# A change to a kernel

A Trainium2 kernel in raw Bass. Each change is traced through the code before it is run; then its result is given, and at the end why.

## The inputs

From the reference program:

~~~python
kernel_name = 'mk_gnn_resnorm_d4_gnn_r32_4f6c92'
~~~

The reference program's inputs, by name, type and shape:

~~~text
x: float32 [50000, 128]
src: int32 [25000]
dst: int32 [25000]
edge_attr_64: float32 [25000, 64]
L0_gnn_W1: float32 [128, 64]
L0_gnn_al1: float32 [4, 16]
L0_gnn_ar1: float32 [4, 16]
L0_gnn_b1: float32 [64]
L0_gnn_W2: float32 [64, 128]
L0_gnn_al2: float32 [1, 128]
L0_gnn_ar2: float32 [1, 128]
L0_gnn_b2: float32 [128]
L1_gnn_W: float32 [128, 128]
L1_gnn_b: float32 [128]
L2_gnn_W1: float32 [192, 128]
L2_gnn_b1: float32 [128]
L2_gnn_W2: float32 [128, 128]
L2_gnn_b2: float32 [128]
L2_gnn_Wm: float32 [128, 128]
L2_gnn_bm: float32 [128]
L2_gnn_Wx: float32 [128, 128]
L2_gnn_bx: float32 [128]
L2_gnn_Ws: float32 [128, 128]
L2_gnn_bs: float32 [128]
L3_gnn_W: float32 [128, 128]
L3_gnn_att: float32 [1, 256]
L3_gnn_bias: float32 [128]
~~~

## The kernel

This version passes the check below. Parts that the changes do not touch are left out, as marked.

~~~python
from contextlib import ExitStack
import concourse.bass as bass
from concourse import mybir
F32 = mybir.dt.float32
BF16 = mybir.dt.bfloat16
I32 = mybir.dt.int32
U32 = mybir.dt.uint32
U8 = mybir.dt.uint8
ALU = mybir.AluOpType
ACT = mybir.ActivationFunctionType
X = mybir.AxisListType.X
P = 128
N, E, F = 50000, 25000, 128
HEADS, HID = 4, 16
HF = HEADS * HID
FW = HF + HEADS
PW = FW + HEADS
HW = HF + 1
EF = 64
GT = 4
GE = GT * P
NG = -(-E // GE)
NT = NG * GT
# ... lines 24 to 26 left out
RING = 4
# ... lines 28 to 42 left out
def program(nc, x, src, dst, ea, W1, al1, ar1, b1, W2, al2, ar2, b2, L1W, L1b,
            M1, m1, M2, m2, Mm, bm, Mx, bx, Ms, bs, W3, att, b4, out):
    def dram(name, shape, dt=F32):
        return nc.dram_tensor(name, shape, dt, kind="Internal").ap()
    hidden_t = dram("hidden_t", (N, HW))
    x1_t = dram("x1_t", (N, F))
    x3_t = dram("x3_t", (N, F))
# ... lines 50 to 55 left out
    with ExitStack() as ctx:
        def sb(name, shape, dt=F32):
            return ctx.enter_context(nc.sbuf_tensor(name, shape, dt))
# ... lines 59 to 62 left out
        before = sb("before", [P, NQ])
        after = sb("after", [P, NQ])
# ... lines 65 to 86 left out
        b1c = sb("b1c", [HF, 4])
# ... lines 88 to 91 left out
        hcol = sb("hcol", [HF, P])
        hconst = sb("hconst", [P, DK, HW])
# ... lines 94 to 110 left out
        endd = sb("endd", [P, 2])
        cont = sb("cont", [P, EP], U8)
        idx = sb("idx", [P, 4, NT + 8], I32)
# ... lines 114 to 120 stand in the diff
            return big[:, start * GE:start * GE + n]
        bload = part(0, 2 * F).rearrange("p (n f) -> p n f", f=F)
        alb = part(1, 2 * F).rearrange("p (n f) -> p n f", f=F)
        e_src, e_dst, e_prev, e_next = (part(2 + n, CH).bitcast(I32) for n in range(4))
# ... lines 125 to 134 left out
        ring = sb("ring", [P, RING, 2, GT, F])
        ringf = ring[:, :, :, :, :].rearrange("p r a t f -> p r a (t f)")
        outr = sb("outr", [P, RING, GT, F])
        outf = outr[:, :, :, :].rearrange("p r t f -> p r (t f)")
# ... lines 139 to 151 left out
        wide = [blocks[n].rearrange("p (h c) -> p h c", h=HEADS) for n in (0, 1, 2, 9, 4, 5, 6)]
# ... lines 153 to 173 left out
        alpha = sb("alpha", [P, NT, HEADS])
        own = sb("own", [P, NT])
        carry = sb("carry", [P, 4, HEADS])
# ... lines 177 to 183 left out
        def S(name):
            return sem_of(shared(name)[0])
        SHARED = {
            "in": (4, {"a": 2 * GT * 16, "c": GT * 16, "e": GT * 16, "g": GT * 16}),
# ... lines 188 to 194 stand in the diff
            "z": (1, {"d": 1, "e": 1, "f": 1, "h": 1}),
            "din": (4, {"n": 32, "m": 32}),
            "var": (1, {"d": 1, "e": 1, "f": 1, "h": 1}),
# ... lines 198 to 204 left out
        def shared(name):
            tag, _, kind = name.partition("_")
            slot = kind[-1] if kind[-1:].isdigit() else ""
            kind = kind[:-1] if slot else kind
# ... lines 209 to 215 stand in the diff
                    return "g_" + kind + slot, start
                start += per * uses
        def wait(eng, name, n):
            sem_name, start = shared(name)
            eng.wait_ge(sem_of(sem_name), n + start)
            if eng is nc.sync and not isinstance(n, int):
                pause(eng)
        def pause(eng):
            pass
        phases = {}
        def arrive(eng):
            phases[eng] = phases.get(eng, 0) + 1
            eng.drain().then_inc(phase, 1)
        def barrier(eng):
            arrive(eng)
            eng.wait_ge(phase, 5 * phases[eng])
        def groups(eng, step):
            for g in range(NG):
                step(g // RING, g % RING)
        def pipeline(eng, stages, between=()):
            least, most = min(lag for lag, _ in stages), max(lag for lag, _ in stages)
            parts = len(between)
            ends = {RING * (1 + (BODIES - 1) * (n + 1) // parts): between[n] for n in range(parts)}
            for g in range(least, NG + most):
                if g in ends:
                    ends[g]()
                for lag, stage in stages:
                    if 0 <= g - lag < NG:
                        stage((g - lag) // RING, (g - lag) % RING)
        def count(eng, name, i, j, lag=0, per=1):
            n = RING * i + j + 1 - lag
            if isinstance(n, int) and n <= 0:
                return
            wait(eng, name, n * per)
        def slot_done(eng, name, i, j, per, lag=0):
            n = i + 1 - lag
            if isinstance(n, int) and n <= 0:
                return
            wait(eng, f"{name}{j}", n * per)
        class Chain:
            def __init__(self, eng, name):
                self.eng, self.sem, self.n, self.base, self.per = eng, S(name), 0, 0, None
# ... lines 258 to 268 left out
            def hold(self):
                self.eng.wait_ge(self.sem, self.base + self.n)
# ... lines 271 to 273 left out
        def four(g):
            return bass.ds(g * GT, GT)
# ... lines 276 to 281 left out
        def prep_sync(sp):
# ... lines 283 to 309 left out
            for to, frm in edges:
                sp.dma_start(to, frm).then_inc(S("edges"), 16)
            for to, frm in loads:
                sp.dma_start(to, frm).then_inc(w, 16)
# ... lines 314 to 332 left out
        def prep_tensor(pe):
# ... lines 334 to 343 left out
            for m in range(6):
                if m % 2 == 0 and m:
                    pe.wait_ge(S("torow"), m)
# ... lines 347 to 350 left out
            pe.wait_ge(S("torow"), 6)
# ... lines 352 to 368 left out
            nc.tensor.matmul(bank[4][:, 0:HW], hcol[:], W2x[:, 0:HW], start=True, stop=True).then_inc(S("hrow0"), 1)
        rowsrc = [cv[:, 0, :], cv[:, 2, :], cv[:, 3, :], cv[:, 4, :], last, cv[:, 5, :]]
        raw4 = [msg[:, 0, n, :] for n in range(4)]
        def prep_vector(v):
# ... lines 373 to 398 left out
            for to, frm in ((penf, keepf), (penb, keepb), (headp, head), (tailp, tail)):
                c.do(v.tensor_scalar(to[:], frm[:], -1.0, BIG, ALU.add, ALU.mult))
# ... lines 401 to 424 left out
            for m in range(6):
                v.wait_ge(S("rowps"), m + 1)
                to = idx[:, m, GT:GT + NT] if m < 4 else (lastR if m == 4 else invR)[:, :]
                to = to.rearrange("p (q r) -> p r q", r=2)
# ... lines 429 to 435 stand in the diff
            for n, to in ((0, W1x[:, HF:FW]), (1, W1r[:])):
                c.link(v.tensor_tensor(tmpw[:, 0:HF], W1x[:, 0:HF], alb[:, 0, n * HF:(n + 1) * HF], ALU.mult))
                c.link(v.tensor_reduce(to, tmpw[:, 0:HF].rearrange("p (h d) -> p h d", h=HEADS), X, ALU.add))
            c.do(v.tensor_copy(W2x[:, 0:HF], ident[0:HF, 0:HF]))
            for n in range(2):
                c.link(v.tensor_tensor(tmpw[0:HF, :], W2_s[0:HF, :], hT[0:HF, 0, n, 0:F], ALU.mult))
                c.link(v.tensor_reduce(W2x[:, HF + n:HF + n + 1], tmpw[0:HF, :], X, ALU.add))
# ... lines 443 to 476 left out
            v.tensor_scalar(hcol[:], ones[0:HF, :], b1c[:, 3:4], None, ALU.mult).then_inc(S("hcol"), 1)
            v.wait_ge(S("hrow0"), 1)
            for n in range(DK):
                c.do(v.tensor_copy(hconst[:, n, :], bank[4][:, 0:HW]))
            c.hold()
        def prep_scalar(a):
# ... lines 483 to 515 stand in the diff
                s = j % 2
                count(v, tag + "_z", i, j)
                for k in range(GT):
                    ins = v.bn_stats(stats[:, k, :], z[:, s, k, :])
                ins.then_inc(S(tag + "_bn"), 1)
            return stage
        def norm_var(v, tag):
            def stage(i, j):
                count(v, tag + "_bn", i, j)
                pause(v)
# ... lines 526 to 529 left out
        def norm_rate(v, tag):
            def stage(i, j):
                count(v, tag + "_sd", i, j)
                count(v, tag + "_row", i, j, 2)
                v.reciprocal(rn[:, j % 2, :, 0], sd[:, 0:GT]).then_inc(S(tag + "_rc"), 1)
            return stage
# ... lines 536 to 542 left out
        def norm_mask(v):
            def stage(i, j):
                s = j % 2
                count(v, "e_rm", i, j)
                v.tensor_tensor(rn[:, s], rn[:, s], lastR[:, four(RING * i + j)].unsqueeze(2).to_broadcast([P, GT, 2]),
# ... lines 548 to 552 left out
        def norm_apply(frm, to, sc):
            for k in range(GT):
                ins = nc.scalar.activation(to[:, k, :], frm[:, k, :], ACT.Identity,
# ... lines 556 to 558 left out
        def softmax_tensor(pe, turn, nh, lg, work, spread):
            ee, fs, bs_ = work[3], work[4], work[5]
            fm, bm_ = work[1], work[2]
            if spread is not None:
                kind = spread[0]
# ... lines 564 to 594 left out
        def softmax_vector(v, turn, nh, work, spread, guard, to):
# ... lines 596 to 607 left out
            if spread is not None:
                kind = spread[0]
# ... lines 610 to 683 left out
        def is_last(i):
            return isinstance(i, int) and i == BODIES
        def dense_load(sp, tag, i, j):
            if not is_last(i):
                sp.dma_start(xin[j], xmain[:, bass.ds((RING * i + j) * DK, DK), :]).then_inc(S(f"{tag}_din{j}"), 32)
# ... lines 689 to 697 left out
        def stat_turn(i, j):
            wait(nc.tensor, f"n_din{j}", 32 * (i + 1))
# ... lines 700 to 715 left out
        def statistics(v):
            def stage(i, j):
                s = j % 2
                cols = bass.ds((RING * i + j) * DK, DK)
                wait(v, f"n_din{j}", 32 * (i + 1))
                count(v, "n_moments", i, j, 1)
                for k in range(DK):
                    ins = v.bn_stats(stats[:, k, :], xin[j][:, k, :])
                ins.then_inc(S("n_seen"), 1)
                count(v, "n_cross", i, j, 2)
                for k in range(DP, DK):
                    for n in range(4):
                        at = (k - DP) * 4 + n
                        ins = v.tensor_tensor_reduce(waste[at // DK][:, at % DK, :], xin[j][:, k, :], biasc[:, n, :],
                                                     1.0 / F, 0.0, ALU.mult, ALU.add, dotv[:, s, k - DP, n:n + 1])
                ins.then_inc(S("n_dotv"), 1)
                count(v, "n_dmm", i, j)
                pause(v)
                v.tensor_copy(cross[:, bass.ds((RING * i + j) * DK, DP), :],
                              bank[4 + s][:, 0:4 * DP].rearrange("p (k n) -> p k n", n=4)).then_inc(S("n_dots"), 1)
                count(v, "n_dotv", i, j)
                pause(v)
                v.tensor_copy(cross[:, bass.ds((RING * i + j) * DK + DP, DK - DP), :], dotv[:, s]) \
                    .then_inc(S("n_cross"), 1)
                count(v, "n_seen", i, j)
                count(v, "n_stat", i, j, 2)
                pause(v)
                for k in range(DK):
                    ins = v.bn_aggr(mv[:, s, k, :], stats[:, k, :])
                ins.then_inc(S("n_moments"), 1)
                count(v, "n_moments", i, j)
                pause(v)
                v.tensor_copy(stat[:, cols, :], mv[:, s]).then_inc(S("n_stat"), 1)
            return stage
        def rates_vector(v):
            c = Chain(v, "rates_dve")
            var, w, r, root = temps
            def layer(n):
                def step():
                    c.hold()
                    c.link(v.scalar_tensor_tensor(var, cross[:, :, n], 2.0, w if n else stat[:, :, 1],
                                                  ALU.mult, ALU.add))
                    v.tensor_scalar(var, var, BB[:, 5 * n:5 * n + 1], None, ALU.add).then_inc(S("rates_var"), 1)
                    v.wait_ge(S("rates_root"), n + 1)
                    here = (rates[:, 0, :], r, rates[:, 3, :], rate4)[n]
                    c.link(v.reciprocal(here, rates[:, 2, :] if n == 1 else root))
                    for m in range(n + 1, 4):
                        c.do(v.scalar_tensor_tensor(cross[:, :, m], cross[:, :, m], BB[:, 4 * n + m:4 * n + m + 1],
                                                    here, ALU.add, ALU.mult))
                    if n < 3:
                        c.link(v.tensor_tensor(w, here, here, ALU.mult))
                        c.do(v.tensor_tensor(w, w, var, ALU.mult))
                    if n == 0:
                        c.do(v.scalar_tensor_tensor(rates[:, 1, :], stat[:, :, 0], -1.0, here, ALU.mult, ALU.mult))
                    if n == 2:
                        c.do(v.tensor_tensor(here, here, r, ALU.mult))
                    c.hold()
                return step
            return [layer(n) for n in range(4)]
        def rates_scalar(a):
            var, root = temps[0], temps[3]
            def layer(n):
                def step():
                    a.wait_ge(S("rates_var"), n + 1)
                    if n == 2:
                        a.wait_ge(S("rates_root"), 2)
                    nc.scalar.activation(rates[:, 2, :] if n == 1 else root, var, ACT.Sqrt, bias=epsc[:]) \
                        .then_inc(S("rates_root"), 1)
# ... lines 784 to 790 left out
        def last_sync(sp, tag):
            def load(i, j):
                count(sp, tag + "_y", i, j, RING)
                main, tail_too = last_columns(x3_t, i, j, tag)
                done = S(f"{tag}_in{j}")
                if tail_too:
                    sp.dma_start(ring[:, j, 1, 0:DTAIL, :], main).then_inc(done, 16)
                    sp.dma_start(ring[0:NTAIL, j, 1, DTAIL, :], x3_t[NJ * P:N, :]).then_inc(done, 16)
                else:
                    sp.dma_start(ring[:, j, 1, :, :], main).then_inc(done, 32)
            def store(i, j):
                count(sp, tag + "_y", i, j)
                main, tail_too = last_columns(out, i, j, tag)
                done = S(f"{tag}_out{j}")
                if tail_too:
                    sp.dma_start(main, y4[j][:, 0:DTAIL, :]).then_inc(done, 16)
                    sp.dma_start(out[NJ * P:N, :], y4[j][0:NTAIL, DTAIL, :]).then_inc(done, 16)
                else:
                    sp.dma_start(main, y4[j]).then_inc(done, 32)
            return load, store
        def last_ended(sp, tag):
            for j in range(RING):
                wait(sp, f"{tag}_out{j}", 32 * (BODIES + (j == 0)))
        def last_sum(v, tag):
            def stage(i, j):
                count(v, tag + "_y", i, j, RING)
                pause(v)
                start = (RING * i + j) * DH + (NG * DH if tag == "q" else 0)
                v.tensor_copy(rate[:, j, 0, 0:DH], rate4[:, bass.ds(start, DH)]).then_inc(S(tag + "_rate"), 1)
                wait(v, f"{tag}_in{j}", 32 * (i + 1))
                v.tensor_tensor(ring[:, j, 1], ring[:, j, 1], biasc[:, 3:4, :].to_broadcast([P, DH, F]), ALU.add) \
                    .then_inc(S(tag + "_s"), 1)
            return stage
        def last_rows(a, tag):
            def stage(i, j):
# ... lines 826 to 828 left out
                for k in range(DH):
                    ins = nc.scalar.activation(y4[j][:, k, :], ring[:, j, 1, k, :], ACT.Copy,
                                               scale=rate[:, j, 0, k:k + 1])
                ins.then_inc(S(tag + "_y"), 1)
            return stage
        def a_pool(pool):
# ... lines 835 to 845 stand in the diff
                if not is_last(i):
                    sp.dma_start(main[:, bass.ds((RING * i + j) * DK, DK), :], hconst[:]).then_inc(S("hfill"), 16)
                else:
                    sp.dma_start(main[:, NJ - DLAST:NJ, :], hconst[:, 0:DLAST, :]).then_inc(S("hfill"), 16)
                    sp.dma_start(hidden_t[NJ * P:N, :], hconst[0:NTAIL, 0, :]).then_inc(S("hfill"), 16)
            pipeline(sp, [(0, stat_load(sp)), (1, fill)])
            sp.wait_ge(S("cont_in"), 16)
            sp.wait_ge(S("hfill"), 16 * (NG + 1))
        def a_tensor(pe):
            def turn(i, j):
                wait(pe, f"a_in{j}", (i + 1) * 2 * GT * 16)
                count(pe, "a_xT", i, j, 1)
                for n in range(2):
                    for c in range(GT):
                        ins = nc.tensor.transpose(bank[2 + n][:, c * P:(c + 1) * P], ring[:, j, n, c, :], ident[:])
# ... lines 861 to 870 left out
            pipeline(pe, [(-1, stat_turn), (0, turn), (-1, stat_products), (0, project)])
        def a_scalar(a):
            def columns(i, j):
                s = j % 2
                slot_done(a, "a_in", i, j, 2 * GT * 16)
                a.dma_start(edge_row(xd_e, RING * i + j), ringf[:, j, 1, :]).then_inc(S(f"a_out{j}"), 16)
                count(a, "a_tr", i, j)
                count(a, "a_mm", i, j, 2)
                for n in range(2):
                    ins = nc.scalar.activation(xT[:, s, n, :], bank[2 + n][:], ACT.Copy)
                ins.then_inc(S("a_xT"), 1)
            def feats(i, j):
                s = j % 2
                count(a, "a_mm", i, j)
                pause(a)
                o = bank[6 + s][:, 0:GT * PW].rearrange("p (c f) -> p c f", f=PW)
                nc.scalar.activation(feat[:, four(RING * i + j), :], o[:, :, 0:FW], ACT.Copy)
                nc.scalar.activation(alpha[:, four(RING * i + j), :], o[:, :, FW:PW], ACT.Copy) \
                    .then_inc(S("a_feat"), 1)
            pipeline(a, [(-1, stat_columns), (0, columns), (0, feats)])
# ... lines 891 to 900 stand in the diff
            return t[bass.ds(g, 1)].rearrange("a p f -> (a p) f")
        def weigh(v, i, j, frm, width, heads, rev=False):
            s = j % 2
            g = RING * i + j
            if rev:
                g = NG - 1 - g
            if frm is None:
                slot_done(v, "h_xs", i, j, 16)
                pause(v)
                rowsv = ring[:, j, 0, :, 0:width]
            else:
                rowsv = frm[:, four(g), 0:width]
            o = msg[:, s, :, 0:width]
            if heads > 1:
                d = width // heads
                return v.tensor_tensor(o.rearrange("p t (h d) -> p t h d", h=heads),
                                       rowsv.rearrange("p t (h d) -> p t h d", h=heads),
                                       alpha[:, four(g), 0:heads].unsqueeze(3).to_broadcast([P, GT, heads, d]),
                                       ALU.mult)
            return v.tensor_tensor(o, rowsv, alpha[:, four(g), 0:1].to_broadcast([P, GT, width]), ALU.mult)
        def next_of(i, j):
            return (i, j + 1) if j + 1 < RING else (i + 1, 0)
        def scan_sum(v, tag, i, j, width, src_ap, dst_t, rev=False, op=None, c=None):
            s = j % 2
            g = RING * i + j
            m = cont[0:width, bass.ds(g * GE, GE)]
            o = dst_t[0:width, s, :]
            start = isinstance(i, int) and i == 0 and j == 0
            ini = 0.0 if start else (dst_t[0:width, 1 - s, 0:1] if rev else dst_t[0:width, 1 - s, GE - 1:GE])
            if rev:
                o, src_ap = o[:, ::-1], src_ap[:, ::-1]
            return v.tensor_tensor_scan(o, m, src_ap, ini, ALU.mult, ALU.add)
        def weighing(v, tag, frm, width, heads, rev=False):
            def stage(i, j):
                count(v, tag + "_tr", i, j, 2)
                pause(v)
                weigh(v, i, j, frm, width, heads, rev).then_inc(S(tag + "_msg"), 1)
            return stage
        def scanning(v, tag, width, rev=False):
            def stage(i, j):
                s = j % 2
                count(v, tag + "_tr", i, j)
                if not (isinstance(i, int) and i == 0 and j == 0):
                    count(v, tag + "_scan", i, j, 1)
                count(v, tag + "_mm", i, j, 2)
# ... lines 946 to 969 stand in the diff
                s = j % 2
                count(pe, tag + "_msg", i, j)
                count(pe, tag + "_scan", i, j, 2)
                pause(pe)
                for c in range(GT):
                    ins = nc.tensor.transpose(bank[s][0:width, c * P:(c + 1) * P], msg[:, s, c, 0:width], ident[:])
                ins.then_inc(S(tag + "_tr"), 1)
            return stage
        def b_tensor(pe):
            def project(i, j):
# ... lines 980 to 982 left out
                for c in range(GT):
                    ins = nc.tensor.matmul(bank[2 + s][:, c * (HF + 2):(c + 1) * (HF + 2)],
                                           hT[0:HF, s, 2, c * P:(c + 1) * P], W2x[:], start=True, stop=True)
                ins.then_inc(S("b_mm"), 1)
            pipeline(pe, [(0, turning(pe, "b", HF)), (1, project)])
        def b_scalar(a):
            def expo(i, j):
                s = j % 2
                count(a, "b_min", i, j)
                nc.scalar.activation(hT[0:HF, s, 1, :], hT[0:HF, s, 1, :], ACT.Exp).then_inc(S("b_exp"), 1)
            def rows(i, j):
                s = j % 2
                count(a, "b_mm", i, j)
                slot_done(a, "b_sc", i, j, GT * 16, 1)
                ps = bank[2 + s][:, 0:GT * (HF + 2)].rearrange("p (c f) -> p c f", f=HF + 2)
                nc.scalar.activation(outr[:, j, :, 0:HW], ps[:, :, 0:HW], ACT.Copy).then_inc(S("b_row"), 1)
                nc.scalar.activation(own[:, four(RING * i + j)], ps[:, :, HW], ACT.Copy).then_inc(S("b_er"), 1)
            pipeline(a, [(0, expo), (1, rows)], rates_scalar(a))
# ... lines 1001 to 1024 stand in the diff
                v.tensor_copy(rate[:, j], rates[:, :, bass.ds((RING * i + j) * DK, DK)]).then_inc(S("m_rate"), 1)
                wait(v, f"m_din{j}", 32 * (i + 1))
                v.tensor_tensor(xin[j], xin[j], spread_bias(0), ALU.add).then_inc(S("m_s1"), 1)
            def middle_sum(i, j):
# ... lines 1029 to 1038 left out
            def middle_rows(i, j):
                s = j % 2
                uses = 2 * i + j // 2
                if not (isinstance(uses, int) and uses == 0):
                    wait(v, f"m_y3_out{s}", 32 * uses)
                count(v, "m_s3", i, j)
# ... lines 1045 to 1051 stand in the diff
            def load(i, j):
                count(sp, "m_y1", i, j, RING)
                dense_load(sp, "m", i, j)
            def store(n, name):
                def stage(i, j):
# ... lines 1057 to 1060 left out
                    done = S(f"m_{name}_out{s}")
                    if not is_last(i):
                        sp.dma_start(mains[n][:, bass.ds((RING * i + j) * DK, DK), :], y[n][s]).then_inc(done, 32)
                    else:
                        sp.dma_start(mains[n][:, NJ - DLAST:NJ, :], y[n][s][:, 0:DLAST, :]).then_inc(done, 16)
                        sp.dma_start(tables[n][NJ * P:N, :], y[n][s][0:NTAIL, DLAST, :]).then_inc(done, 16)
                return stage
            pipeline(sp, [(0, load), (3, store(0, "y1")), (4, store(1, "y3"))])
            for name in ("y1", "y3"):
                for s in range(2):
                    wait(sp, f"m_{name}_out{s}", 32 * len(range(s, NG, 2)))
        def c_scalar(a):
            def copy(i, j):
                slot_done(a, "c_in", i, j, GT * 16)
                pause(a)
                nc.scalar.activation(feat[:, four(RING * i + j), 0:HF], ring[:, j, 0, :, 0:HF], ACT.Copy)
                nc.scalar.activation(logit[:, four(RING * i + j), 0], ring[:, j, 0, :, HF], ACT.Copy) \
                    .then_inc(S("c_copy"), 1)
            def stored(name, i, j):
                uses = 2 * i + j // 2
                if not (isinstance(uses, int) and uses == 0):
                    wait(a, f"m_{name}_out{j % 2}", 32 * uses)
# ... lines 1083 to 1091 left out
            def middle_rows(i, j):
                stored("y3", i, j)
                count(a, "m_s3", i, j)
                for k in range(DH):
                    ins = nc.scalar.activation(y[1][j % 2][:, k, :], s23[:, k, :], ACT.Copy,
# ... lines 1097 to 1109 stand in the diff
                wait(v, f"{tag}_ld{s}", 16 * (2 * i + j // 2 + 1))
                count(v, tag + "_row", i, j, 2)
                v.tensor_tensor(z[:, s], bank[2 + s][:].rearrange("p (t f) -> p t f", f=F), xload[:, s], ALU.add) \
# ... lines 1113 to 1119 stand in the diff
                s = j % 2
                count(pe, tag + "_scan", i, j)
                count(pe, tag + "_z", i, j, 2)
                if b:
                    nc.tensor.matmul(bank[2 + s][:], ones[0:1, 0:P], brow[:], start=True, stop=False)
                k = width if b else width + 1
# ... lines 1126 to 1129 left out
            if not b:
                wait(pe, tag + "_ones", 1)
            pipeline(pe, [(0, turning(pe, tag, width)), (1, project)])
        def attend_scalar(a, tag, stored):
            def step(i, j):
                s = j % 2
                norm_sqrt(a, tag, i, j)
                if stored:
                    last_rows(a, "p")(i, j)
                count(a, tag + "_st", i, j)
                slot_done(a, tag + "_sc", i, j, GT * 16, 1)
                if stored:
# ... lines 1142 to 1154 stand in the diff
            def load(i, j):
                s = j % 2
                g = RING * i + j
                count(sp, tag + used, i, j, 2)
                sp.dma_start(xloadf[:, s, :], edge_row(table, NG - 1 - g if rev else g)) \
                    .then_inc(S(f"{tag}_ld{s}"), 16)
            def rows(i, j):
                g = RING * i + j
                count(sp, tag + "_msg", i, j, RING)
                sp.dma_start(ringf[:, j, 0, :], edge_row(more, NG - 1 - g if rev else g)) \
                    .then_inc(S(f"{tag}_xs{j}"), 16)
            def store(i, j):
                g = RING * i + j
                count(sp, tag + "_row", i, j)
                sp.dma_start(edge_row(to, NG - 1 - g if rev else g), outf[:, j, :]).then_inc(S(f"{tag}_out{j}"), 16)
            if more is None:
                last_load, last_store = last_sync(sp, last)
                pipeline(sp, [(0, load), (0, last_load), (3, last_store), (3, store)])
                last_ended(sp, last)
            else:
                pipeline(sp, [(-1, rows), (1, load)])
            if to is not None:
                for j in range(RING):
                    wait(sp, f"{tag}_out{j}", 16 * (BODIES + (j == 0)))
# ... lines 1179 to 1188 stand in the diff
                slot_done(pe, "e_in", i, j, GT * 16)
                count(pe, "e_scan", i, j, 2)
                for c in range(GT):
                    ins = nc.tensor.transpose(bank[s][:, c * P:(c + 1) * P], ring[:, j, 0, c, :], ident[:])
                ins.then_inc(S("e_tr"), 1)
            def project(i, j):
# ... lines 1195 to 1197 left out
                for c in range(GT):
                    ins = nc.tensor.matmul(bank[2 + s][:, c * F:(c + 1) * F], G[:, s, c * P:(c + 1) * P], L1T[:],
                                           start=True, stop=True)
# ... lines 1201 to 1210 stand in the diff
                count(v, "e_mm", i, j)
                wait(v, f"e_ld{s}", 16 * (2 * i + j // 2 + 1))
                count(v, "e_row", i, j, 2)
                for k in range(GT):
                    ins = v.scalar_tensor_tensor(z[:, s, k, :], bank[2 + s][:, k * F:(k + 1) * F],
                                                 invR[:, bass.ds(g * GT + k, 1)], xload[:, s, k, :],
                                                 ALU.mult, ALU.add)
                ins.then_inc(S("e_zp"), 1)
            def add_bias(i, j):
                s = j % 2
# ... lines 1221 to 1227 stand in the diff
            def step(i, j):
                s = j % 2
                norm_sqrt(a, "e", i, j)
                last_rows(a, "q")(i, j)
                count(a, "e_st", i, j)
                slot_done(a, "e_out", i, j, 16, 1)
                norm_apply(z[:, s], outr[:, j], rn[:, s]).then_inc(S("e_row"), 1)
            groups(a, step)
        eaR = ring[:, 0:2, 1, :, 0:EF]
        def f_sync(sp):
# ... lines 1238 to 1240 left out
            def load(i, j):
                s = j % 2
                g = NG - 1 - (RING * i + j)
                count(sp, "f_tr", i, j, 2)
                sp.dma_start(ring[:, s, 0].rearrange("p t f -> p (t f)"), edge_row(x2_e, g)) \
                    .then_inc(S(f"f_x{s}"), 16)
                if isinstance(i, int) and i == 0 and j == 0:
                    full = (E - (NG - 1) * GE) // P
                    base = (NG - 1) * GE
                    wait(sp, "f_pad", 1)
# ... lines 1251 to 1254 left out
                else:
                    sp.dma_start(eaR[:, s], ea[bass.ds(g * GE, GE), :].rearrange("(c p) f -> p c f", p=P)) \
                        .then_inc(S(f"f_ea{s}"), 32)
            def store(i, j):
                g = NG - 1 - (RING * i + j)
                count(sp, "f_row", i, j)
                sp.dma_start(edge_row(x3_e, g), outf[:, j, :]).then_inc(S(f"f_out{j}"), 16)
            pipeline(sp, [(-1, load), (3, store)])
            for j in range(RING):
                wait(sp, f"f_out{j}", 16 * (BODIES + (j == 0)))
        def f_tensor(pe):
            def turn(i, j):
                s = j % 2
                uses = 2 * i + j // 2 + 1
                wait(pe, f"f_x{s}", 16 * uses)
                wait(pe, f"f_ea{s}", 32 * uses)
# ... lines 1271 to 1309 left out
        def f_scalar(a):
# ... lines 1311 to 1325 left out
            def means(i, j):
                s = j % 2
                g = NG - 1 - (RING * i + j)
                count(a, "f_back", i, j)
                count(a, "f_z", i, j, 2)
                pause(a)
                for c in range(GT):
                    ins = nc.scalar.activation(zA[:, s, c, :], bank[6][:, c * F:(c + 1) * F], ACT.Copy,
                                               scale=invR[:, bass.ds(g * GT + c, 1)])
                ins.then_inc(S("f_zA"), 1)
            def columns(i, j):
                s = j % 2
                count(a, "f_mm2", i, j)
                count(a, "f_back", i, j, 2)
                nc.scalar.activation(aT[:, s, :], bank[4][:], ACT.Copy).then_inc(S("f_aT"), 1)
            def root(i, j):
                norm_sqrt(a, "f", i, j)
            def apply(i, j):
                s = j % 2
                count(a, "f_st", i, j)
                slot_done(a, "f_sc", i, j, GT * 16, 1)
                slot_done(a, "f_out", i, j, 16, 1)
                norm_apply(z[:, s], outr[:, j], rn[:, s]).then_inc(S("f_row"), 1)
# ... lines 1349 to 1358 stand in the diff
                start = isinstance(i, int) and i == 0 and j == 0
                if start:
                    v.wait_ge(S("cont_in"), 32)
# ... lines 1362 to 1365 left out
                m = cont[:, bass.ds((RING * i + j) * GE, GE)]
# ... lines 1367 to 1369 left out
            def penalty(i, j):
                m = cont[:, bass.ds((RING * i + j) * GE, GE)]
                count(v, "f_max", i, j, 2)
                pause(v)
                v.tensor_scalar(neg[:, j % 2, :], m, -1.0, -FAR, ALU.add, ALU.mult).then_inc(S("f_neg"), 1)
            def totals(i, j):
                s = j % 2
                start = isinstance(i, int) and i == 0 and j == 0
# ... lines 1378 to 1388 left out
            def columns(i, j):
                s = j % 2
                count(v, "f_mm2", i, j)
                count(v, "f_back", i, j, 2)
                v.scalar_tensor_tensor(bT2[:, s, :], bank[5][:], m3c[:], X2T[:, j, :], ALU.add, ALU.add) \
                    .then_inc(S("f_bT"), 1)
            def residual(i, j):
# ... lines 1396 to 1401 left out
            pipeline(v, [(3, scale), (-1, spread), (0, penalty), (0, totals), (2, residual), (2, norm_stats(v, "f")),
                         (2, norm_var(v, "f")), (1, columns)])
        def g_pool(pool):
# ... lines 1405 to 1423 stand in the diff
                    for k in range(GT):
                        frm = ring[:, j, 0, k, :] if n else xload[:, s, k, :]
                        c.do(v.tensor_tensor_reduce(msg[:, n, k, :], frm, attb[:, n, :], 1.0, 0.0, ALU.mult, ALU.add,
                                                    dots[:, k, n:n + 1]))
                c.hold()
                pause(v)
                v.tensor_copy(own[:, four(g)], dots[:, 0:GT, 0])
                v.tensor_copy(logit[:, four(g), 0], dots[:, 0:GT, 1]).then_inc(S("g_dot"), 1)
                count(v, "g_dot", i, j)
            groups(v, step)
        def g_sync(sp):
# ... lines 1435 to 1439 left out
            def step(i, j):
                if not is_last(i):
                    load(*next_of(i, j))
                slot_done(sp, "g_in", i, j, GT * 16)
                sp.dma_start(edge_row(xs_e, RING * i + j), ringf[:, j, 0, :]).then_inc(S(f"g_out{j}"), 16)
            groups(sp, step)
            for j in range(RING):
                wait(sp, f"g_out{j}", 16 * (BODIES + (j == 0)))
# ... lines 1448 to 1467 left out
            linear_sync(sp, "h", x3_e, None, True, "_z", xs_e)
            barrier(sp)
        @block.gpsimd
# ... lines 1471 to 1476 stand in the diff
            barrier(pool)
# ... lines 1478 to 1492 stand in the diff
            prep_tensor(pe)
            barrier(pe)
            a_tensor(pe)
            barrier(pe)
            softmax_tensor(pe, 0, HEADS, feat[:, :, HF:FW], wide, None)
# ... lines 1498 to 1502 left out
            attend_tensor(pe, "d", HF, W2_s, 0)
# ... lines 1504 to 1513 left out
        def _(a):
# ... lines 1515 to 1518 left out
            softmax_scalar(a, 0, HEADS, wide)
# ... lines 1520 to 1536 left out
        def _(v):
# ... lines 1538 to 1541 left out
            softmax_vector(v, 0, HEADS, wide, None, None, alpha[:, :, 0:HEADS])
            b_vector(v)
            barrier(v)
            c_vector(v)
# ... lines 1546 to 1552 stand in the diff
            f_vector(v)
            barrier(v)
# ... lines 1555 to 1561 stand in the diff
        'L2_gnn_b2', 'L2_gnn_Wm', 'L2_gnn_bm', 'L2_gnn_Wx', 'L2_gnn_bx', 'L2_gnn_Ws', 'L2_gnn_bs', 'L3_gnn_W',
        'L3_gnn_att', 'L3_gnn_bias']
def kernel(**inputs):
# ... lines 1565 to 1570 left out
    for name in _INS:
        a = _np.ascontiguousarray(inputs[name])
        arrays[f"in_{name}_dram"] = a
        args.append(nc.dram_tensor(f"in_{name}_dram", a.shape, _mybir.dt.from_np(a.dtype), kind="ExternalInput").ap())
    args.append(nc.dram_tensor("out_0_dram", (N, F), _mybir.dt.float32, kind="ExternalOutput").ap())
# ... lines 1576 to 1578 left out
~~~

## The check

Each version is built for the chip and then run in the instruction-level simulator with its race detector on. The run must end, and the outputs must be finite and agree with the reference within bounds. A version can fail by a data race, a semaphore race, a deadlock, NaN or inf, wrong values, a read of memory that it has not written, or a refusal by the build. The simulator fills memory that was never written with NaN and refuses most reads of bytes that still belong to an earlier tile.

## Change 1, to the kernel above

~~~diff
--- before.py
+++ after.py
@@ -114,7 +114,6 @@
         SRC, DST, LAST, FIRST = range(4)
         lastR = sb("lastR", [P, NT])
         invR = sb("invR", [P, NT])
-        ixr = sb("ixr", [P, RING, 2, GT], I32)
         big = sb("big", [P, NT * FW + 2 * GE])
         feat = big[:, 0:NT * FW].rearrange("p (t f) -> p t f", f=FW)
         def part(start, n):
@@ -188,7 +187,6 @@
             "out": (4, {"a": 16, "d": 16, "e": 16, "f": 16, "g": 16}),
             "sc": (4, {"b": GT * 16, "d": GT * 16, "f": GT * 16, "h": GT * 16}),
             "ld": (2, {"d": 16, "e": 16, "g": 16, "h": 16}),
-            "ix": (1, {"a": 2, "b": 1, "c": 1, "d": 1, "e": 1, "f": 1, "g": 1, "h": 1}),
             "tr": (1, {"a": 1, "b": 1, "d": 1, "e": 1, "f": 1, "h": 1}),
             "scan": (1, {"b": 1, "d": 1, "e": 1, "h": 1}),
             "mm": (1, {"a": 1, "b": 1, "d": 1, "e": 1, "h": 1}),
@@ -209,7 +207,7 @@
             ways, users = SHARED.get(kind, (0, {}))
             if tag not in users or bool(slot) != (ways > 1):
                 return name, 0
-            uses = len(range(int(slot), NG, ways)) if slot else NG + (kind == "ix")
+            uses = len(range(int(slot), NG, ways)) if slot else NG
             start = 0
             for t, per in users.items():
                 if t == tag:
@@ -429,7 +427,6 @@
                 v.tensor_copy(to, bank[m % 2][:, 0:2 * P].rearrange("p (r q) -> p r q", r=2)[:, :, 0:NQ]) \
                     .then_inc(S("torow"), 1)
             v.wait_ge(S("torow"), 6)
-            index_first(v, "a_ix", (SRC, DST))
             v.memset(ones[:], 1.0)
             v.memset(epsc[:], EPS)
             v.wait_ge(S("weights"), 16 * LOADS)
@@ -483,33 +480,18 @@
             a.wait_ge(S("b1min"), 1)
             nc.scalar.activation(b1c[:, 3:4], b1c[:, 1:2], ACT.Exp).then_inc(S("b1exp"), 1)
         LOADS = 26
-        def index_columns(v, name, kinds, gathered, per, i, j, rev=False):
-            s = (j + 2) % RING
-            uses = i if j < 2 else i + 1
-            if not (isinstance(uses, int) and uses == 0):
-                wait(v, f"{gathered}{s}", uses * per)
-                pause(v)
-            g = RING * i + j + 2
-            if rev:
-                g = NG - 1 - g
-            for n, kind in enumerate(kinds):
-                v.tensor_copy(ixr[:, s, n, :], idx[:, kind, four(g + 1)]).then_inc(S(name), 1)
-        def index_first(v, name, kinds, rev=False):
-            for s in range(2):
-                g = NG - 1 - s if rev else s
-                for n, kind in enumerate(kinds):
-                    v.tensor_copy(ixr[:, s, n, :], idx[:, kind, four(g + 1)]).then_inc(S(name), 1)
-        def indices(eng, name, kinds, i, j):
-            wait(eng, name, (RING * i + j + 1) * kinds)
-        def gather(pool, to, table, s, n, done):
+        def at_tiles(step):
+            for g in range(NG):
+                step(g // RING, g % RING)
+        def gather(pool, to, table, kind, g, done):
             for c in range(GT):
                 nc.gpsimd.indirect_dma_start(
-                    to(c), None, table, bass.IndirectOffsetOnAxis(ap=ixr[:, s, n, c:c + 1].bitcast(U32), axis=0)
+                    to(c), None, table, bass.IndirectOffsetOnAxis(ap=idx[:, kind, (g + 1) * GT + c:(g + 1) * GT + c + 1].bitcast(U32), axis=0)
                 ).then_inc(done, 16)
-        def scatter(pool, frm, table, s, n, done):
+        def scatter(pool, frm, table, kind, g, done):
             for c in range(GT):
                 nc.gpsimd.indirect_dma_start(
-                    table, bass.IndirectOffsetOnAxis(ap=ixr[:, s, n, c:c + 1].bitcast(U32), axis=0), frm(c), None,
+                    table, bass.IndirectOffsetOnAxis(ap=idx[:, kind, (g + 1) * GT + c:(g + 1) * GT + c + 1].bitcast(U32), axis=0), frm(c), None,
                     bounds_check=N - 1, oob_is_err=False).then_inc(done, 16)
         def norm_stats(v, tag):
             def stage(i, j):
@@ -835,11 +817,9 @@
             def step(i, j):
                 count(pool, "a_tr", i, j, RING)
                 slot_done(pool, "a_out", i, j, 16, 1)
-                indices(pool, "a_ix", 2, i, j)
-                pause(pool)
-                gather(pool, lambda c: ring[:, j, 0, c, :], x, j, 0, S(f"a_in{j}"))
-                gather(pool, lambda c: ring[:, j, 1, c, :], x, j, 1, S(f"a_in{j}"))
-            groups(pool, step)
+                gather(pool, lambda c: ring[:, j, 0, c, :], x, SRC, RING * i + j, S(f"a_in{j}"))
+                gather(pool, lambda c: ring[:, j, 1, c, :], x, DST, RING * i + j, S(f"a_in{j}"))
+            at_tiles(step)
         def a_sync(sp):
             main = hidden_t[0:NJ * P, :].rearrange("(p j) f -> p j f", p=P)
             def fill(i, j):
@@ -891,10 +871,7 @@
             for j in range(RING):
                 wait(a, f"a_out{j}", 16 * (BODIES + (j == 0)))
         def a_vector(v):
-            def columns(i, j):
-                if not is_last(i):
-                    index_columns(v, "a_ix", (SRC, DST), "a_in", 2 * GT * 16, i, j)
-            pipeline(v, [(0, columns), (0, statistics(v))])
+            pipeline(v, [(0, statistics(v))])
             wait(v, "a_feat", NG)
             v.tensor_tensor(feat[:, :, HF:FW], feat[:, :, HF:FW], alpha[:], ALU.add)
         def edge_row(t, g):
@@ -946,24 +923,19 @@
                 scan_sum(v, tag, i, j, width, bank[s][0:width, :], G, rev).then_inc(S(tag + "_scan"), 1)
             return stage
         def b_vector(v):
-            index_first(v, "b_ix", (LAST,))
             def split(i, j):
                 s = j % 2
                 count(v, "b_scan", i, j)
                 v.tensor_scalar(hT[0:HF, s, 0, :], G[0:HF, s, :], b1c[:, 0:1], 0.0, ALU.add, ALU.max)
                 v.tensor_scalar(hT[0:HF, s, 1, :], G[0:HF, s, :], b1c[:, 0:1], 0.0, ALU.add, ALU.min) \
                     .then_inc(S("b_min"), 1)
-            def columns(i, j):
-                if not is_last(i):
-                    index_columns(v, "b_ix", (LAST,), "b_sc", GT * 16, i, j)
             def join(i, j):
                 s = j % 2
                 count(v, "b_mm", i, j, 2)
                 count(v, "b_exp", i, j)
                 v.scalar_tensor_tensor(hT[0:HF, s, 2, :], hT[0:HF, s, 1, :], -1.0, hT[0:HF, s, 0, :],
                                        ALU.add, ALU.add).then_inc(S("b_h"), 1)
-            pipeline(v, [(-1, weighing(v, "b", feat, HF, HEADS)), (1, join), (0, scanning(v, "b", HF)), (0, split),
-                         (2, columns)],
+            pipeline(v, [(-1, weighing(v, "b", feat, HF, HEADS)), (1, join), (0, scanning(v, "b", HF)), (0, split)],
                      rates_vector(v))
         def turning(pe, tag, width):
             def stage(i, j):
@@ -1001,24 +973,16 @@
         def b_pool(pool):
             def step(i, j):
                 count(pool, "b_row", i, j)
-                indices(pool, "b_ix", 1, i, j)
-                pause(pool)
-                scatter(pool, lambda c: outr[:, j, c, 0:HW], hidden_t, j, 0, S(f"b_sc{j}"))
-            groups(pool, step)
+                scatter(pool, lambda c: outr[:, j, c, 0:HW], hidden_t, LAST, RING * i + j, S(f"b_sc{j}"))
+            at_tiles(step)
             for j in range(RING):
                 wait(pool, f"b_sc{j}", GT * 16 * (BODIES + (j == 0)))
         def c_pool(pool):
             def step(i, j):
                 count(pool, "c_copy", i, j, RING)
-                indices(pool, "c_ix", 1, i, j)
-                pause(pool)
-                gather(pool, lambda c: ring[:, j, 0, c, 0:HW], hidden_t, j, 0, S(f"c_in{j}"))
-            groups(pool, step)
+                gather(pool, lambda c: ring[:, j, 0, c, 0:HW], hidden_t, SRC, RING * i + j, S(f"c_in{j}"))
+            at_tiles(step)
         def c_vector(v):
-            index_first(v, "c_ix", (SRC,))
-            def columns(i, j):
-                if not is_last(i):
-                    index_columns(v, "c_ix", (SRC,), "c_in", GT * 16, i, j)
             def first_sum(i, j):
                 count(v, "m_y3", i, j, RING)
                 pause(v)
@@ -1045,7 +1009,7 @@
                 v.tensor_tensor(y[1][s][:, DH:DK, :], s23[:, DH:DK, :],
                                 rate[:, j, 3, DH:DK].unsqueeze(2).to_broadcast([P, DK - DH, F]), ALU.mult) \
                     .then_inc(S("m_y3b"), 1)
-            pipeline(v, [(0, columns), (1, middle_sum), (-1, first_sum), (1, middle_rows)])
+            pipeline(v, [(1, middle_sum), (-1, first_sum), (1, middle_rows)])
         def spread_bias(n):
             return biasc[:, n:n + 1, :].to_broadcast([P, DK, F])
         def c_sync(sp):
@@ -1097,13 +1061,9 @@
                                                scale=rate[:, j, 3, k:k + 1])
                 ins.then_inc(S("m_y3"), 1)
             pipeline(a, [(0, first_rows), (0, copy), (1, middle_rows)])
-        def attend_vector(v, tag, frm, width, kind, rev):
-            index_first(v, tag + "_ix", (kind,), rev)
+        def attend_vector(v, tag, frm, width, rev):
             if width < P:
                 v.memset(G[width:width + 1, :, :], 1.0).then_inc(S(tag + "_ones"), 1)
-            def columns(i, j):
-                if not is_last(i):
-                    index_columns(v, tag + "_ix", (kind,), tag + "_sc", GT * 16, i, j, rev)
             def residual(i, j):
                 s = j % 2
                 count(v, tag + "_mm", i, j)
@@ -1113,7 +1073,7 @@
                     .then_inc(S(tag + "_z"), 1)
             pipeline(v, [(0, scanning(v, tag, width, rev)), (2, norm_rate(v, tag)),
                          (-1, weighing(v, tag, frm, width, 1, rev)), (2, norm_shift(v, tag)), (1, residual),
-                         (2, columns), (1, norm_stats(v, tag))] +
+                         (1, norm_stats(v, tag))] +
                      ([(0, last_sum(v, "p"))] if tag == "d" else []) + [(1, norm_var(v, tag))])
         def attend_tensor(pe, tag, width, W, b):
             def project(i, j):
@@ -1142,13 +1102,12 @@
                     slot_done(a, tag + "_out", i, j, 16, 1)
                 norm_apply(z[:, s], outr[:, j], rn[:, s]).then_inc(S(tag + "_row"), 1)
             groups(a, step)
-        def attend_pool(pool, tag, table):
+        def attend_pool(pool, tag, table, kind, rev):
             def step(i, j):
+                g = RING * i + j
                 count(pool, tag + "_row", i, j)
-                indices(pool, tag + "_ix", 1, i, j)
-                pause(pool)
-                scatter(pool, lambda c: outr[:, j, c, :], table, j, 0, S(f"{tag}_sc{j}"))
-            groups(pool, step)
+                scatter(pool, lambda c: outr[:, j, c, :], table, kind, NG - 1 - g if rev else g, S(f"{tag}_sc{j}"))
+            at_tiles(step)
             for j in range(RING):
                 wait(pool, f"{tag}_sc{j}", GT * 16 * (BODIES + (j == 0)))
         def linear_sync(sp, tag, table, to, rev, used, more=None, last=None):
@@ -1179,10 +1138,8 @@
         def e_pool(pool):
             def step(i, j):
                 count(pool, "e_tr", i, j, RING)
-                indices(pool, "e_ix", 1, i, j)
-                pause(pool)
-                gather(pool, lambda c: ring[:, j, 0, c, :], x1_t, j, 0, S(f"e_in{j}"))
-            groups(pool, step)
+                gather(pool, lambda c: ring[:, j, 0, c, :], x1_t, SRC, RING * i + j, S(f"e_in{j}"))
+            at_tiles(step)
         def e_tensor(pe):
             def turn(i, j):
                 s = j % 2
@@ -1201,10 +1158,6 @@
                 ins.then_inc(S("e_mm"), 1)
             pipeline(pe, [(0, turn), (1, project)])
         def e_vector(v):
-            index_first(v, "e_ix", (SRC,))
-            def columns(i, j):
-                if not is_last(i):
-                    index_columns(v, "e_ix", (SRC,), "e_in", GT * 16, i, j)
             def residual(i, j):
                 s = j % 2
                 g = RING * i + j
@@ -1221,7 +1174,7 @@
                 count(v, "e_zp", i, j)
                 v.tensor_tensor(z[:, s], z[:, s], bias[:, 1:2, :].to_broadcast([P, GT, F]), ALU.add) \
                     .then_inc(S("e_z"), 1)
-            pipeline(v, [(0, columns), (0, scanning(v, "e", P)), (2, norm_rate(v, "e")), (1, residual),
+            pipeline(v, [(0, scanning(v, "e", P)), (2, norm_rate(v, "e")), (1, residual),
                          (2, norm_shift(v, "e", True)), (1, add_bias), (2, norm_mask(v)), (1, norm_stats(v, "e")),
                          (0, last_sum(v, "q")), (1, norm_var(v, "e"))])
         def e_scalar(a):
@@ -1349,10 +1302,7 @@
             pipeline(a, [(0, relu), (-1, edges), (3, apply), (0, message), (2, means), (1, columns), (2, root)])
         def f_vector(v):
             v.memset(eaR[:, 0], 0.0).then_inc(S("f_pad"), 1)
-            index_first(v, "f_ix", (FIRST,), True)
             def scale(i, j):
-                if not is_last(i):
-                    index_columns(v, "f_ix", (FIRST,), "f_sc", GT * 16, i, j, True)
                 norm_rate(v, "f")(i, j)
                 norm_shift(v, "f")(i, j)
             def spread(i, j):
@@ -1405,19 +1355,14 @@
             def step(i, j):
                 slot_done(pool, "g_out", i, j, 16, 1)
                 count(pool, "g_dot", i, j, RING)
-                indices(pool, "g_ix", 1, i, j)
-                pause(pool)
-                gather(pool, lambda c: ring[:, j, 0, c, :], x3_t, j, 0, S(f"g_in{j}"))
-            groups(pool, step)
+                gather(pool, lambda c: ring[:, j, 0, c, :], x3_t, SRC, RING * i + j, S(f"g_in{j}"))
+            at_tiles(step)
         def g_vector(v):
             c = Chain(v, "g_dve")
-            index_first(v, "g_ix", (SRC,))
             def step(i, j):
                 s = j % 2
                 g = RING * i + j
                 c.at(i, j)
-                if not is_last(i):
-                    index_columns(v, "g_ix", (SRC,), "g_in", GT * 16, i, j)
                 wait(v, f"g_ld{s}", 16 * (2 * i + j // 2 + 1))
                 slot_done(v, "g_in", i, j, GT * 16)
                 for n in range(2):
@@ -1471,6 +1416,7 @@
         def _(pool):
             prep_pool(pool)
             arrive(pool)
+            pool.wait_ge(S("torow"), 2)
             a_pool(pool)
             barrier(pool)
             b_pool(pool)
@@ -1478,15 +1424,15 @@
             c_pool(pool)
             barrier(pool)
             barrier(pool)
-            attend_pool(pool, "d", x1_t)
+            attend_pool(pool, "d", x1_t, LAST, False)
             barrier(pool)
             e_pool(pool)
             barrier(pool)
-            attend_pool(pool, "f", x3_t)
+            attend_pool(pool, "f", x3_t, FIRST, True)
             barrier(pool)
             g_pool(pool)
             barrier(pool)
-            attend_pool(pool, "h", out)
+            attend_pool(pool, "h", out, FIRST, True)
             barrier(pool)
         @block.tensor
         def _(pe):
@@ -1546,7 +1492,7 @@
             barrier(v)
             softmax_vector(v, 1, 1, slim, (last,), None, alpha[:, :, 0:1])
             barrier(v)
-            attend_vector(v, "d", feat, HF, LAST, False)
+            attend_vector(v, "d", feat, HF, False)
             barrier(v)
             e_vector(v)
             barrier(v)
@@ -1555,7 +1501,7 @@
             g_vector(v)
             barrier(v)
             softmax_vector(v, 2, 1, slim, (first,), 1e-16, alpha[:, :, 0:1])
-            attend_vector(v, "h", None, P, FIRST, True)
+            attend_vector(v, "h", None, P, True)
             barrier(v)
 _INS = ['x', 'src', 'dst', 'edge_attr_64', 'L0_gnn_W1', 'L0_gnn_al1', 'L0_gnn_ar1', 'L0_gnn_b1', 'L0_gnn_W2',
         'L0_gnn_al2', 'L0_gnn_ar2', 'L0_gnn_b2', 'L1_gnn_W', 'L1_gnn_b', 'L2_gnn_W1', 'L2_gnn_b1', 'L2_gnn_W2',
~~~

### Trace

1. The hunks, in order.
- `ixr` [P, 4, 2, 4] I32 is deleted, freeing 128 bytes per partition.
- The `"ix"` row leaves `SHARED`, and `uses` loses its `+ (kind == "ix")`.
- `index_first(v, "a_ix", ...)` leaves `prep_vector`.
- `index_columns`, `index_first` and `indices` go. `at_tiles` arrives. `gather` and `scatter` take `kind, g` and read `idx` directly.
- `a_pool`, `b_pool`, `c_pool`, `e_pool`, `g_pool` and `attend_pool` drop the index wait.
- `a_vector`, `b_vector`, `c_vector`, `attend_vector`, `e_vector`, `f_vector` and `g_vector` drop the column stages.
- The gpsimd block gains `pool.wait_ge(S("torow"), 2)`. Call sites pass `kind` and `rev`.

2. Index values. E = 25000 and GE = 512 give NG = 49 and NT = 196. The vector writes `idx[:, m, GT:GT + NT]`, columns 4 to 199. The new operand is column `(g + 1) * GT + c`. For g = 0 that is 4..7, for g = 24 it is 100..103, and for g = 48 it is 196..199. The old copy took `four(g + 1)`, which is `bass.ds((g + 1) * GT, GT)`, the same columns. The second axis has NT + 8 = 204 columns, so nothing runs out of bounds. The slice is [P, 1], int32 bitcast to uint32, as the old one was, and SBUF is legal for it.

3. Kinds. `SRC, DST, LAST, FIRST = range(4)`. Each new call is set against the old fill: a SRC/DST, b LAST, c SRC, d LAST forward, e SRC, f FIRST reversed, g SRC, h FIRST reversed. The old fills were `(SRC, DST)`, `(LAST,)`, `(SRC,)`, `LAST, False`, `(SRC,)`, `(FIRST,), True`, `(SRC,)`, `FIRST, True`. Reversed trip 0 uses group 48 and trip 48 uses group 0. `f_sync` stores with `g = NG - 1 - (RING * i + j)`, so the data group agrees.

4. Does the first gather see written indices? Pool only arrives after `prep_pool`; it does not wait at a barrier before `a_pool`. The order comes from `pool.wait_ge(S("torow"), 2)`. The vector loop does one `tensor_copy(...).then_inc(S("torow"), 1)` per m. Before m = 1 it waits `rowps` 2, and each copy covers all rows of its kind through `[:, :, 0:NQ]` in the `(q r)` view. Value 2 therefore means m = 0 and m = 1 are done, SRC and DST. The increments sit on DVE instructions, whose queue is strict FIFO, so m = 2 cannot supply the second count. The copies for m = 2 and 3 write other bytes of `idx`, disjoint from the two rows that Pool reads. `torow` has an empty kind, so `shared` returns the bare name with start 0.

5. Does the earlier release (2 where it used to be after 6) expose memory? The a gathers write `ring[:, j, 0..1]`. While they start, PE still transposes `rowsrc` entries 2 to 5, and prep loads may still land. `e_src` to `e_next`, `bload` and `alb` lie in `big`; `raw4` is in `msg`; `hcol`, `hconst` and `tmpw` are named apart from `ring`. The definition of `cv` and much of `prep_sync` are left out. If one of those lay in `ring`, the lower count would matter. No printed line puts one there, so this stays a small residual risk.

6. Later kinds. LAST is first used in `b_pool`, after Pool's second phase: `arrive` makes 1, `barrier` makes 2 and waits 10. Ten needs every engine's second arrival, and the vector's comes after prep and a. FIRST is used later still. No printed line writes `idx` after prep, so an in-flight index read has no writer to race.

7. Did the index wait also guard the data slots? Slot by slot:
- a: `count(pool, "a_tr", i, j, RING)` at g = 4 waits 1, the PE reads of slot 0; `slot_done(pool, "a_out", i, j, 16, 1)` waits the ACT-issued store from that slot. At g = 48 the counts are 45 and 12 * 16 = 192. Both readers are covered.
- c: `c_copy` with lag RING covers both ACT reads; the increment is on the later one of a FIFO engine. The old index path waited only for `c_in`, a gather completion, and never protected these reads.
- e: `e_tr` with lag RING. The `last_sync` traffic is in half 1 of `ring`, the gathers in half 0.
- g: `g_out` lag 1 and `g_dot` lag RING; `c.hold()` precedes the `g_dot` increment, so the reduces have finished.

8. Scatter sources. b scatters `outr[:, j]` after `count(pool, "b_row", i, j)`. ACT refills slot j only after `slot_done(a, "b_sc", i, j, GT * 16, 1)`: at g = 4 that is 64, all four DMAs of g = 0. d, f and h have the same `_sc` wait in their scalar stage. The old chain put scatter g + 4 after scatter g through `b_sc`; now ACT's wait followed by `b_row` gives that same order.

9. Can a shared semaphore be met by the wrong increments? For `a_in0`, use 1 reaches 128 from eight DMAs of 16. Use 2 is issued only after `a_tr` reaches 1, which PE raises after waiting for 128. For `b_sc0`, the next scatter needs `b_row` 5, behind ACT's wait for 64. The d, f and h scatters repeat that. Phase starts for `in` and `sc` do not depend on `ix`, and removing the `ix` term leaves `uses` for every other kind unchanged: for the four-way kinds 13 for slot 0 and 12 for slots 1 to 3, for `ld` 25 and 24, else NG.

10. Pipelines after stage removal. `b_vector` lost lag 2, so its range is -1 to 49. Its `between` keys are 4 * (1 + 11 * (n + 1) // 4), i.e. 12, 24, 36 and 48, all inside, so all four rate layers still run. ACT's range is 0 to 49 with the same keys. `a_vector` keeps least 0, c keeps -1 and 1, and d, e, h and f keep their extremes. No waited semaphore loses its producer: every `_ix` increment and every printed `_ix` wait go together.

11. Could a deleted DVE copy have separated a same-engine write and read? The Trainium skill's VectorE page warns that the DRAIN does not make such a read safe and that a semaphore or an intervening op does. In `f_vector`, `scale` now begins with `norm_rate`, which waits for `_sd` and `_row`. In `g_vector`, `c.at` is followed by waits on `g_ld` and `g_in`, and the reduces read DMA data. In `attend_vector`, the `G` ones memset touches row HF = 64, while the scan writes rows 0 to 63; PE waits for `_ones`. `e_vector` moves from `scanning` to `norm_rate`, and residual to shift, with counts in the printed stages. `index_columns` was outside `Chain`, so `g_dve` counts hold.

12. Weighing. Values, order, slots and semaphore arithmetic close on printed lines. The riskiest new access is Pool's first read of `idx[:, DST, 4:5]`, before any barrier; it closes on `pool.wait_ge(S("torow"), 2)`. What remains is an alias of `ring` in unprinted prep lines, which would show as a data race. The forecast is a pass.

Verdict before the run: it passes the check (chance of passing: 88 in 100).

### Result

The version passed the check. It also gave the right result on a Trainium2 chip.

## Why change 1 passed

A near version failed with a data race:

~~~text
RaceCondition: Single-core race (core 0)
READ(idx) without proper synchronization with prior op WRITE(idx) which is DVE instruction #6, but this READ is only synchronized with DVE instructions through #0.
Prior Instruction I-18949 : DVE Memset out=[dt.int32@idx_set:[[816, 128], [1, 816]]] mode=Const constant=0  update:S[prep_dve]++1
Current Instruction I-2093 :  PL DMACopy out=[dt.float32@ring_set:[[4096, 128], [1, 128]]] in=[dt.float32@in_x_dram_set:[[128, 50000], [1, 128]], dt.uint32@idx_set+4:[[816, 128], [1, 1]], R[Pool_last_index_2091]] queue=qPoolDynamic mode=Copy oob_is_err=True cce_op=AluOpType.bypass single_packet=False ant_dge_precooked=False  update:S[g_in0]+=16
~~~

From that version to this one:

~~~diff
--- before.py
+++ after.py
@@ -1417,4 +1417,5 @@
             prep_pool(pool)
             arrive(pool)
+            pool.wait_ge(S("torow"), 2)
             a_pool(pool)
             barrier(pool)
~~~

The change makes Pool's indirect DMAs read their row numbers straight from `idx`, so the `a_ix` wait that stood between the Vector engine's index work and the first gather is gone. Pool only runs `arrive(pool)` before `a_pool`, and `arrive` waits for no other engine. What orders the read is `pool.wait_ge(S("torow"), 2)`: `prep_vector` writes `idx[:, m, GT:GT + NT]` and raises `torow` once per m, so 2 means the SRC and DST rows are written. LAST and FIRST are first read after Pool's `barrier`, which waits for every engine's second arrival.

The near version differs by that one line. Its message names a Pool DMACopy that reads one uint32 per partition at `idx_set+4`, from `in_x_dram`, raising `g_in0`, and finds it synchronized with DVE only "through #0". Offset 4 is column `(0 + 1) * GT + 0` of SRC, the first gather of `a_pool`. The writer named is the DVE Memset over all 816 columns, which is 4 * 204. In the passing version the `torow` copies follow that memset in the Vector engine's program; the lines that tie the two are left out, likely a wait on `prep_dve`.

The trace in hindsight. The forecast was right, and step 4 decided it by finding the wait and counting its increments. Step 12 called the DST column the riskiest access; the near run met the fault at the earlier SRC column 4, under the same wait. Step 4 considered only the copies as writers of `idx`; the message adds a Memset over all of it, whose line is not printed. Step 5's doubt about an alias of `ring` in left-out prep lines is settled by the clean run as far as the race detector sees. Steps 5 and 11 rested in part on left-out lines.

To carry over. When a copied index buffer and its semaphore are removed so that a DMA reads the original table, check that the first read in the first phase still waits for the table's writer, since an arrival without a wait does not order the arriving engine's reads after another engine's writes.
